# A change to a kernel

A Trainium2 kernel in raw Bass. Each change is traced through the code before it is run; then its result is given, and at the end why.

## The inputs

The reference program's inputs, by name, type and shape:

~~~text
L0_attn_a_x: float32 [8, 512, 128]
L0_attn_a_Wq: float32 [128, 128]
L0_attn_a_Wk: float32 [128, 32]
L0_attn_a_Wv: float32 [128, 32]
L0_attn_a_Wo: float32 [128, 128]
L0_attn_b_w_qkv: float32 [128, 3072]
L0_attn_b_w_out: float32 [1024, 128]
L0_attn_b_ln_g: float32 [128]
L0_attn_b_ln_b: float32 [128]
L0_attn_b_mem_beta: float32 [1, 16, 1, 1]
L0_ffn_gate_w: float32 [128, 8]
L0_ffn_gate_b: float32 [8]
L0_ffn_w1: float32 [8, 128, 512]
L0_ffn_b1: float32 [8, 512]
L0_ffn_w2: float32 [8, 512, 128]
L0_ffn_b2: float32 [8, 128]
L1_attn_a_W_in: float32 [128, 128]
L1_attn_a_b_in: float32 [128]
L1_attn_a_B_mat: float32 [128, 16]
L1_attn_a_C_mat: float32 [16, 128]
L1_attn_a_W_B: float32 [128, 128]
L1_attn_a_b_B: float32 [128]
L1_attn_a_W_D: float32 [128, 128]
L1_attn_a_b_D: float32 [128]
L1_attn_a_W_out: float32 [128, 128]
L1_attn_a_b_out: float32 [128]
L1_attn_a_W_ig: float32 [128, 16]
L1_attn_a_b_ig: float32 [16]
L1_attn_a_W_fg: float32 [128, 16]
L1_attn_a_b_fg: float32 [16]
L1_attn_a_gamma: float32 [128]
L1_attn_a_beta: float32 [128]
L1_attn_b_time_decay: float32 [128]
L1_attn_b_time_first: float32 [128]
L1_attn_b_time_mix_k: float32 [1, 1, 128]
L1_attn_b_time_mix_v: float32 [1, 1, 128]
L1_attn_b_time_mix_r: float32 [1, 1, 128]
L1_attn_b_W_key: float32 [128, 128]
L1_attn_b_W_value: float32 [128, 128]
L1_attn_b_W_receptance: float32 [128, 128]
L1_attn_b_W_output: float32 [128, 128]
L1_ffn_w_gate: int32 [384, 128]
L1_ffn_w_up: int32 [384, 128]
L1_ffn_w_down: int32 [128, 384]
~~~

## The kernel

This version passes the check below. Parts that the changes do not touch are left out, as marked.

~~~python
from contextlib import ExitStack
import math
import numpy as np
import concourse.bass as bass
from concourse import mybir
P = 128
B, T = 8, 512
N = B * T
F32, BF16 = mybir.dt.float32, mybir.dt.bfloat16
I32 = mybir.dt.int32
ALU, ACT, AX = mybir.AluOpType, mybir.ActivationFunctionType, mybir.AxisListType
HID = 384
HC = HID // P
FREE = 2
ONE = 1
def start_counters(nc, counters):
    with nc.Block() as block:
        @block.sync
        def _(sp):
            for counter in counters:
                sp.sem_inc(counter, ONE)
def batch(b):
    return bass.ds(b * T, T) if not isinstance(b, int) else slice(b * T, b * T + T)
# ... lines 24 to 81 left out
def tail_layer(nc, s, ctx, done, tag):
    counters = []
    def sem(name):
        counters.append(nc.alloc_semaphore(name=f"{tag}_{name}"))
        return counters[-1]
# ... lines 87 to 93 left out
    consts, folded, fold_kept, zeroed = sem("consts"), sem("folded"), sem("fold_kept"), sem("zeroed")
# ... lines 95 to 99 left out
    delta_ready, mixed, keys_ready, values_ready, recept_ready, v_kept, r_kept = (
# ... lines 101 to 103 left out
    parts, num_ready, den_part, den_ready, den_log, inv_ready, wkv_ready, wkv_out = (
        sem("parts"), sem("num_ready"), sem("den_part"), sem("den_ready"), sem("den_log"), sem("inv_ready"),
        sem("wkv_ready"), sem("wkv_out"))
    at = [0]
    def f32(n):
        a = at[0]
        at[0] += n
        return s.work[:, a:a + n]
    S = 16
# ... lines 113 to 115 left out
    xn = {SSM: f32(T), FFN1: f32(T), RWKV: xn_row[:, 1:T + 1], FFN2: f32(T)}
# ... lines 117 to 129 left out
    E = f32(4 * T).rearrange("p (n t) -> p n t", n=4)
# ... lines 131 to 133 left out
    turn = {SSM: 0, FFN1: 1, RWKV: 2, FFN2: 4}
# ... lines 135 to 167 left out
    bank_of = lambda *use: s.bank(slot[use] % 8)
# ... lines 169 to 188 left out
    if s.last:
        @block.sync
        def _(sp):
# ... lines 192 to 196 left out
    def _(pe):
# ... lines 198 to 202 left out
        def fold():
# ... lines 204 to 209 left out
            last = take("fold", 2)
# ... lines 211 to 300 left out
    def _(pool):
# ... lines 302 to 320 left out
    def _(act):
        def square(layer, b):
            act.wait_ge(centered[layer], ONE + b + 1)
            act.wait_ge(normed[layer], ONE + b)
            act.activation(r[layer], bank_of("center", layer, b), ACT.Square).then_inc(squared[layer], 1)
        def roots(layer, b):
            act.wait_ge(var_ready[layer], ONE + b + 1)
            act.activation(r[layer], bank_of("variance", layer, b), ACT.Ln, bias=s.eps[:, 0:1]).then_inc(logged[layer], 1)
            act.wait_ge(logged[layer], ONE + b + 1)
            act.activation(r[layer], r[layer], ACT.Exp, scale=-0.5).then_inc(rstd_ready[layer], 1)
        def keep_gates(b):
# ... lines 332 to 334 left out
            act.activation(ig, bank[0:S, :], ACT.Tanh, bias=half_b[0], scale=0.5).then_inc(gates_kept, 1)
            act.activation(fg, bank[32:32 + S, :], ACT.Tanh, bias=half_b[1], scale=0.5).then_inc(gates_kept, 1)
            act.activation(bx, bank[64:64 + S, :], ACT.Identity, bias=half_b[2], scale=0.5).then_inc(bx_kept, 1)
        def silu(layer, b):
            for c in range(HC):
                act.wait_ge(gate_ready[layer], ONE + HC * b + c + 1)
                act.wait_ge(h_ready[layer], ONE + HC * max(0, b - 1) + (c + 1 if b else 0))
                act.activation(sg[layer][:, c, :], bank_of("gate", layer, b, c), ACT.Silu).then_inc(silued[layer], 1)
        def keep_values(b):
            act.wait_ge(values_ready, ONE + b + 1)
            act.wait_ge(parts, ONE + 3 * b)
            act.activation(v, bank_of("values", b), ACT.Copy).then_inc(v_kept, 1)
        def keep_recept(b):
            act.wait_ge(recept_ready, ONE + b + 1)
            act.wait_ge(num_ready, ONE + b)
            act.activation(rec, bank_of("recept", b), ACT.Tanh, scale=0.5).then_inc(r_kept, 1)
        def tanh(b):
            act.wait_ge(pre_ready, ONE + b + 1)
            act.wait_ge(post_ready, ONE + b)
            act.activation(th, bank_of("pre", b), ACT.Tanh, bias=b_Df).then_inc(tanhed, 1)
# ... lines 355 to 358 left out
        def square2(b):
            act.wait_ge(post_ready, ONE + b + 1)
            act.wait_ge(scaled, ONE + b)
            act.activation(r2, bank_of("post", b), ACT.Square, bias=b_yc).then_inc(squared2, 1)
        def roots2(b):
            act.wait_ge(var2_ready, ONE + b + 1)
            act.activation(r2, bank_of("variance2", b), ACT.Ln, bias=s.eps[:, 0:1]).then_inc(logged2, 1)
# ... lines 366 to 407 left out
    def _(dve):
        def fold():
            dve.memset(gates_w, 0.0).then_inc(zeroed, 1)
            dve.memset(bx_w, 0.0).then_inc(zeroed, 1)
            dve.memset(hs, 0.0).then_inc(zeroed, 1)
# ... lines 413 to 416 left out
            dve.memset(negw_row, 0.0).then_inc(zeroed, 1)
            dve.wait_ge(zeroed, ONE + 4)
# ... lines 419 to 422 left out
            dve.tensor_scalar(negw_row, negw_row, w_pos, None, ALU.subtract).then_inc(zeroed, 1)
            dve.tensor_scalar(neg_w, w_pos, -1.0, None, ALU.mult).then_inc(zeroed, 1)
            dve.wait_ge(folded, ONE + 1)
            dve.tensor_copy(gates_w[:, 64:64 + S], bank_of("fold", 0)[:, 0:S]).then_inc(fold_kept, 1)
            dve.wait_ge(folded, ONE + 2)
            dve.tensor_copy(folds, bank_of("fold", 1)[:, 0:3 * P]).then_inc(fold_kept, 1)
            dve.wait_ge(folded, ONE + 3)
            last = bank_of("fold", 2)
            dve.tensor_copy(gates_f, last[:, 0:P]).then_inc(fold_kept, 1)
            dve.tensor_tensor(b_Df, last[:, P + 1:P + 2], s.b_D, ALU.add).then_inc(fold_kept, 1)
            dve.tensor_copy(b_yc, last[:, P + 2:P + 3]).then_inc(fold_kept, 1)
            dve.scalar_tensor_tensor(gates_b, last[:, P:P + 1], 0.0, s.b_gates, ALU.add, ALU.add).then_inc(fold_kept, 1)
            dve.wait_ge(fold_kept, ONE + 6)
            for n in range(3):
                last = dve.tensor_scalar(half_b[n], gates_b[32 * n:32 * n + S, :], 0.5, None, ALU.mult)
            last.then_inc(fold_kept, 1)
        def product(layer, b):
# ... lines 440 to 446 left out
            dve.tensor_tensor(xn[layer], bank_of("center", layer, b), r[layer], ALU.mult).then_inc(normed[layer], 1)
        def difference(b):
            dve.wait_ge(normed[RWKV], ONE + b + 1)
            dve.wait_ge(zeroed, ONE + 6)
            dve.tensor_tensor(delta, xn[RWKV], before_x, ALU.subtract).then_inc(delta_ready, 1)
# ... lines 452 to 465 left out
        def hidden(layer, b):
            for c in range(HC):
# ... lines 468 to 471 left out
                dve.tensor_tensor(h[layer][:, c, :], bank_of("up", layer, b, c), sg[layer][:, c, :], ALU.mult).then_inc(h_ready[layer], 1)
        def exponents_of(b):
# ... lines 474 to 480 left out
            dve.tensor_tensor(E[:, 0, :], k, now, ALU.subtract).then_inc(exponents, 1)
            dve.scalar_tensor_tensor(E[:, 1, :], before, neg_w, now, ALU.add, ALU.subtract).then_inc(exponents, 1)
            dve.wait_ge(peak_ready, ONE + b + 1)
            dve.scalar_tensor_tensor(E[:, 2, :], k, s.time_first, peak, ALU.add, ALU.subtract).then_inc(exponents, 1)
        def sums(b):
# ... lines 486 to 488 left out
            dve.wait_ge(v_kept, ONE + b + 1)
# ... lines 490 to 493 left out
        def numerator(b):
# ... lines 495 to 497 left out
            dve.tensor_tensor(peak, past, A[:, 0:T], ALU.mult).then_inc(parts, 1)
            dve.tensor_tensor(kv, own, v, ALU.mult).then_inc(parts, 1)
            dve.wait_ge(parts, ONE + 3 * b + 2)
            dve.tensor_tensor(peak, peak, kv, ALU.add).then_inc(parts, 1)
            dve.wait_ge(r_kept, ONE + b + 1)
            dve.wait_ge(parts, ONE + 3 * b + 3)
# ... lines 504 to 508 left out
        def add_wkv(b):
            dve.wait_ge(wkv_out, ONE + b + 1)
            dve.tensor_tensor(s.x[:, batch(b)], s.x[:, batch(b)], bank_of("wkv_out", b), ALU.add).then_inc(added[RWKV], 1)
        def add_down(layer, b):
            dve.wait_ge(down_ready[layer], ONE + b + 1)
            dve.tensor_tensor(s.x[:, batch(b)], s.x[:, batch(b)], bank_of("down", layer, b), ALU.add).then_inc(added[layer], 1)
        def add_ssm(b):
            dve.wait_ge(rstd2_ready, ONE + b + 1)
            dve.scalar_tensor_tensor(t_ssm, bank_of("post", b), b_yc, r2, ALU.add, ALU.mult).then_inc(scaled, 1)
            dve.wait_ge(scaled, ONE + b + 1)
            dve.wait_ge(beta_added, ONE + b + 1)
            dve.scalar_tensor_tensor(s.x[:, batch(b)], t_ssm, s.gamma, s.x[:, batch(b)], ALU.mult, ALU.add).then_inc(added[SSM], 1)
# ... lines 521 to 555 left out
                add_ssm(b[SSM])
            if on[RWKV]:
                quotient(b[RWKV])
            if on[FFN2]:
                add_down(FFN2, b[FFN2])
        dve.wait_ge(added[FFN2], ONE + B)
    return counters
# ... lines 563 to 569 stand in the diff
        counters.append(nc.alloc_semaphore(name=f"{tag}_{name}"))
# ... lines 571 to 578 stand in the diff
    def f32(n):
# ... lines 580 to 622 stand in the diff
        order = []
        for i in range(STEPS):
            for k in range(2):
                if i < MAXIMA:
                    order.append(("max", 2 * i + k))
                if 0 <= i - LAG < MAXIMA:
                    order.append(("exp", 2 * (i - LAG) + k))
        return order
    order = score_uses()
# ... lines 632 to 639 stand in the diff
    def _(sp):
        sp.dma_start(table, s.gqa_tables).then_inc(tables, 16)
        s.load_rest(sp)
        sp.wait_ge(tables, ONE + 16)
# ... lines 644 to 698 stand in the diff
                                   start=True, stop=True)
            elif name == "turn":
                pe.wait_ge(raw_ready, ONE + n + 1)
                for a in range(TILES):
                    mm = pe.transpose(misc[:, a * P:(a + 1) * P], raw[:, a * P:(a + 1) * P], s.ident)
            elif name == "back":
                pe.wait_ge(divided, ONE + 4 * n + 4)
                for a in range(TILES):
                    mm = pe.transpose(misc[:, a * P:(a + 1) * P], on[:, a, :, :].rearrange("p h d -> p (h d)"), s.ident)
            else:
                pe.wait_ge(o_kept, ONE + n + 1)
                mm = pe.matmul(misc, s.Wo, oT, start=True, stop=True)
            mm.then_inc(misc_ready, 1)
# ... lines 712 to 723 stand in the diff
                misc_work(*misc_use(i))
    @block.scalar
# ... lines 726 to 749 stand in the diff
        def keep_raw(Q):
            act.wait_ge(pv_ready, ONE + 4 * Q + 4)
            if Q:
                act.wait_ge(misc_ready, ONE + use["turn", Q - 1] + 1)
            act.activation(raw, pv, ACT.Copy).then_inc(raw_ready, 1)
        def keep_out(b):
            act.wait_ge(misc_ready, ONE + use["back", b] + 1)
            act.activation(oT, misc, ACT.Copy).then_inc(o_kept, 1)
            act.wait_ge(o_kept, ONE + b + 1)
# ... lines 759 to 764 stand in the diff
                    weights(2 * (i - LAG) + k)
            if i % 8 == (LAG + 8) % 8 and 0 <= i - LAG - 8 < MAXIMA:
                keep_raw((i - LAG - 8) // 8)
            if misc_use(i):
                name, n = misc_use(i)
                if name == "keys":
                    keep_keys(n)
                elif name == "queries":
                    keep_queries(n)
                elif name == "back":
                    keep_out(n)
    @block.vector
    def _(dve):
        dve.memset(mrow, 0.0).then_inc(zeroed, 1)
        dve.memset(vaug, 0.0).then_inc(zeroed, 1)
        dve.wait_ge(zeroed, ONE + 2)
# ... lines 781 to 799 stand in the diff
            dve.wait_ge(misc_ready, ONE + use["values", b] + 1)
            if b > 1:
                dve.wait_ge(pv_ready, ONE + 16 * (b - 1))
            dve.tensor_copy(vaug[:, b % 2, :, :, 0:HD],
                            misc[:, 0:TILES * 32].rearrange("p (n g d) -> p n g d", n=TILES, g=KV)).then_inc(v_kept, 1)
            dve.wait_ge(v_kept, ONE + b + 1)
            dve.sem_inc(misc_read, 1)
        def divide(Q):
            turned = misc.rearrange("p (n i c) -> p n i c", n=TILES, i=QUAD)
            q = Q % KV
            dve.wait_ge(misc_ready, ONE + use["turn", Q] + 1)
            dve.reciprocal(inv, turned[:, :, :, HD]).then_inc(inv_ready, 1)
# ... lines 812 to 818 stand in the diff
        def add_out(b):
            dve.wait_ge(misc_ready, ONE + use["out", b] + 1)
            dve.tensor_tensor(s.x[:, batch(b)], s.x[:, batch(b)], misc, ALU.add).then_inc(x_added, 1)
            dve.wait_ge(x_added, ONE + b + 1)
            dve.sem_inc(misc_read, 1)
        for i in range(STEPS):
# ... lines 825 to 830 stand in the diff
                    shift(n)
                elif name == "values":
                    keep_values(n)
                elif name == "turn":
                    divide(n)
                elif name == "out":
                    add_out(n)
# ... lines 838 to 845 left out
def infini_layer(nc, s, ctx, done, tag):
    counters = []
    def sem(name):
        counters.append(nc.alloc_semaphore(name=f"{tag}_{name}"))
        return counters[-1]
# ... lines 851 to 853 left out
    v_ready, v_kept = sem("v_ready"), sem("v_kept")
    scored, masked, row_max, shifted, sm_exp = (
        sem("scored"), sem("masked"), sem("row_max"), sem("shifted"), sem("sm_exp"))
    row_sum, row_inv, weight, weighed, turned = (
        sem("row_sum"), sem("row_inv"), sem("weight"), sem("weighed"), sem("turned"))
# ... lines 859 to 866 left out
    q_ready, o_kept, ot_ready, ot_kept, out_ready, x_added = (
        sem("q_ready"), sem("o_kept"), sem("ot_ready"), sem("ot_kept"), sem("out_ready"), sem("x_added"))
    at = [0]
    def f32(n):
        a = at[0]
        at[0] += n
        return s.work[:, a:a + n]
# ... lines 874 to 878 left out
    D = f32(2 * 512).rearrange("p (i s n) -> p i s n", i=2, s=2)
# ... lines 880 to 911 left out
    part = lambda g: slice(32 * g, 32 * g + 32)
# ... lines 913 to 955 left out
    def _(sp):
        for u in range(UNITS):
            for c in range(2):
# ... lines 959 to 962 left out
                for i in range(1 + c):
                    sp.wait_ge(d_ready, cnt(u, 4, 2 * c + i + 1))
                    for st in range(2):
                        for g in range(G):
                            sp.dma_start(dch[64 * st + 32 * i:64 * st + 32 * i + 32, 256 * g:256 * g + 256],
                                         D[part(g), i, st, :]).then_inc(moved, 16)
    @block.tensor
    def _(pe):
        norm_pe(pe, s, done)
        norm_pe(pe, s, done + B, again=True)
        pe.wait_ge(affine, ONE + B)
# ... lines 974 to 980 left out
        def take(*use):
            if place[use] >= 2:
                pe.wait_ge(*given_back(turns[place[use] - 2]))
            return turn_bank(*use)
        def values(u, n):
# ... lines 986 to 990 left out
        def scores(u, j, free):
# ... lines 992 to 998 left out
            mm.then_inc(scored, 1)
# ... lines 1000 to 1055 left out
        def inner_queries(u, c):
            pe.wait_ge(turned, cnt(u, 2, 2))
            pe.wait_ge(v_kept, cnt(u, 4, 4))
# ... lines 1059 to 1071 left out
            inner(PQ, u, c, QUERY, False).then_inc(q_ready, 1)
# ... lines 1073 to 1191 left out
    def _(act):
# ... lines 1193 to 1224 left out
        def second_half_placed(u):
            act.wait_ge(d_ready, cnt(u, 4, 2))
            act.wait_ge(state_ready, cntp(u, 7, chunk(u, 0)))
            for st in range(2):
                for g in range(G):
                    last = act.activation(dch[64 * st + 32:64 * st + 64, 256 * g:256 * g + 256], D[part(g), 1, st, :], ACT.Copy)
# ... lines 1231 to 1292 left out
    def _(pool):
        def rope(u, n):
# ... lines 1295 to 1303 left out
            else:
                if p > 1:
                    pool.wait_ge(scored, cnt(u, 2, 1))
                for e in range(2):
                    last = pool.tensor_tensor(kb[half(e), p % 2, :, e, :],
# ... lines 1309 to 1312 left out
        def shift(u, j):
# ... lines 1314 to 1341 left out
    def _(dve):
# ... lines 1343 to 1425 left out
        def turn(u, j):
# ... lines 1427 to 1450 left out
        def states_added(u, c):
# ... lines 1452 to 1454 left out
            for e in range(2):
                old = state[half(e), :, :, 64 * e:64 * e + 64]
                change = s.psum[half(e), KB:KB + 2, :].rearrange("p s (c n) -> p s c n", c=CH)
                if m:
                    last = dve.tensor_tensor(old, old, change, ALU.add)
                else:
                    last = dve.tensor_copy(old, change)
# ... lines 1462 to 1538 left out
E, MC = 8, 4
# ... lines 1540 to 1545 left out
def moe_layer(nc, s, ctx, done, tag):
    counters = []
    def sem(name):
        counters.append(nc.alloc_semaphore(name=f"{tag}_{name}"))
        return counters[-1]
# ... lines 1551 to 1555 left out
    turned, xt_ready, staged, up_ready = sem("turned"), sem("xt_ready"), sem("staged"), sem("up_ready")
# ... lines 1557 to 1559 left out
    at = [0]
    def f32(n):
        a = at[0]
        at[0] += n
        return s.work[:, a:a + n]
# ... lines 1565 to 1595 left out
    def _(sp):
# ... lines 1597 to 1599 left out
        with sp.Fori(0, TILES_MOE // 2) as pair:
            t = pair * 2
            for u in range(2):
                sp.wait_ge(turned, ONE + t)
# ... lines 1604 to 1606 left out
    def _(pe):
# ... lines 1608 to 1625 left out
        pe.wait_ge(tokens_scaled, ONE + B)
        with pe.Fori(0, TILES_MOE // 2) as pair:
            t = pair * 2
            for u in range(2):
# ... lines 1630 to 1633 left out
                mm.then_inc(turned, 1)
# ... lines 1635 to 1663 left out
    def _(pool):
# ... lines 1665 to 1685 left out
    def _(act):
# ... lines 1687 to 1689 left out
        with act.Fori(0, TILES_MOE // 2) as pair:
            t = pair * 2
            for u in range(2):
                act.wait_ge(down_ready, ONE + t + u)
                act.wait_ge(up_ready, ONE + t * MC + (u * MC + 2))
                for c in range(2):
                    act.activation(h[:, u, c, :], s.bank(2 + 2 * u)[:, c * R:(c + 1) * R], ACT.Relu,
                                   bias=own[:, u, B1 + c:B1 + c + 1]).then_inc(h_act, 1)
            for u in range(2):
                act.wait_ge(down_ready, ONE + t + (u + 2))
                act.wait_ge(back_ready, ONE + t)
                act.activation(yt[:, u, :], s.bank(6 + u)[:, 0:R], ACT.Identity, bias=own[:, u, B2:B2 + 1]).then_inc(yt_ready, 1)
            for u in range(2):
                act.wait_ge(back_ready, ONE + t + (u + 1))
                act.wait_ge(out_free, ONE + t)
                act.activation(tile_out[:, u, :], s.bank(6 + u)[:, R:2 * R], ACT.Copy).then_inc(y_ready, 1)
    @block.vector
    def _(dve):
# ... lines 1708 to 1719 left out
        dve.tensor_reduce(best, score, AX.X, ALU.max).then_inc(step, 1)
        after(2)
        dve.tensor_tensor(t0, score, wide(best), ALU.subtract).then_inc(step, 1)
        dve.wait_ge(exped, ONE + 1)
        after(3)
        dve.tensor_reduce(best, t0, AX.X, ALU.add).then_inc(step, 1)
# ... lines 1726 to 1730 left out
        for is_best, pool in ((first, score), (t1, t0)):
# ... lines 1732 to 1736 left out
            dve.tensor_reduce(best, pool, AX.X, ALU.max).then_inc(step, 1)
# ... lines 1738 to 1742 left out
            dve.tensor_reduce(best, is_best, AX.X, ALU.max).then_inc(step, 1)
# ... lines 1744 to 1753 left out
        dve.tensor_reduce(best, t1, AX.X, ALU.max).then_inc(step, 1)
# ... lines 1755 to 1760 left out
        dve.tensor_reduce(weight, t0, AX.X, ALU.add).then_inc(step, 1)
        after(n + 7)
        for b in range(B):
            if b == 4:
# ... lines 1765 to 1775 left out
                dve.tensor_reduce(tiles, filled.rearrange("p (e m) -> p e m", e=E), AX.X, ALU.add).then_inc(step, 1)
# ... lines 1777 to 1779 left out
                dve.tensor_tensor(first_row, tiles_upto, tiles, ALU.subtract).then_inc(step, 1)
                dve.tensor_tensor(upto, upto, total, ALU.subtract).then_inc(step, 1)
# ... lines 1782 to 1789 left out
                dve.tensor_reduce(row_f, t0, AX.X, ALU.add).then_inc(step, 1)
# ... lines 1791 to 1799 left out
        dve.tensor_reduce(owner_f, past.rearrange("p (t e) -> p t e", e=E), AX.X, ALU.add).then_inc(step, 1)
# ... lines 1801 to 1804 left out
        with dve.Fori(0, TILES_MOE // 2) as pair:
# ... lines 1806 to 1811 left out
            for u in range(2):
                dve.wait_ge(turned, ONE + t + (u + 1))
# ... lines 1814 to 1821 left out
        for b in range(B):
            dve.wait_ge(result_turned, ONE + b + 1)
            dve.tensor_tensor(s.x[:, batch(b)], s.x[:, batch(b)], s.bank(b % 6), ALU.add).then_inc(x_added, 1)
        dve.wait_ge(x_added, ONE + B)
    return counters
def _columns(sizes):
    at, out = 0, {}
    for name, n in sizes:
        out[name] = (at, at + n)
        at += n
    return out, at
WEIGHTS, WEIGHT_COLS = _columns(
    [("avg", P), ("cent", P), ("ident", P)]
    + [("w_qkv", 3 * CH * P), ("w_out", CH * P), ("ln_g", 1), ("ln_b", 1), ("mem_beta", 4)]
    + [("rope_cos", T), ("rope_sin", T), ("causal", SEG)]
    + [("Wv", 32), ("Wo", P)]
    + [(name, P) for name in ("W_inT", "W_BT", "W_D", "W_outT", "C_mat")] + [(name, 16) for name in ("W_ig", "W_fg", "B_mat")]
    + [(name, 1) for name in ("b_in", "b_B", "b_D", "b_out", "b_gates", "gamma", "beta")]
    + [(name, P) for name in ("W_key", "W_value", "W_receptance", "W_output")]
    + [(name, 1) for name in ("time_decay", "time_first", "mix_k", "mix_v", "mix_r")]
    + [("gate_w", E), ("gate_b", E), ("low_first", E), ("high_first", E), ("before", P), ("ramp", TILES_MOE)]
)
# ... lines 1844 to 1850 stand in the diff
            return ctx.enter_context(nc.sbuf_tensor(name, shape, dt))
        def sem(name):
            return ctx.enter_context(nc.semaphore("norm_" + name))
        w = sb("w", [P, WEIGHT_COLS])
        wf = sb("wf", [P, INT_COLS])
        weight = lambda name: w[:, WEIGHTS[name][0]:WEIGHTS[name][1]]
        integer = lambda name: wf[:, INTS[name][0]:INTS[name][1]]
        s = Shared()
        s.avg, s.cent, s.ident = weight("avg"), weight("cent"), weight("ident")
# ... lines 1860 to 1869 left out
        s.low_first, s.high_first, s.before, s.ramp = weight("low_first"), weight("high_first"), weight("before"), weight("ramp")
# ... lines 1871 to 1873 left out
        s.xn = sb("xn", [P, N])
# ... lines 1875 to 1892 left out
        consts = ctx.enter_context(nc.semaphore("consts"))
        s.stored = ctx.enter_context(nc.semaphore("stored"))
        start_counters(nc, norm_counters)
        with nc.Block() as block:
            @block.sync
            def _(sp):
# ... lines 1899 to 1902 left out
            def _(dve):
# ... lines 1904 to 1917 left out
        def dequantise(dve):
            dve.tensor_scalar(wf[:, :], wi, float(np.float32(1.0 / 127.0)), None, ALU.mult).then_inc(consts, 1)
            dve.wait_ge(consts, 2)
        s.load_rest, s.clear_rows, s.rest_there, s.dequantise = load_rest, clear_rows, rest_there, dequantise
        s.out = out
        done = 0
        for n, kind in enumerate(layers):
            s.last = n == len(layers) - 1
            with ExitStack() as own:
                counters = LAYERS[kind](nc, s, own, done, f"l{n}")
            nc.all_engine_barrier()
            nc.clear_and_free_semaphores(counters)
            nc.all_engine_barrier()
            done += 2 * B if kind == "infini" else B
LAYERS = {"tail": tail_layer, "gqa": gqa_layer, "infini": infini_layer,
          "moe": moe_layer}
# ... lines 1934 to 1949 stand in the diff
    angle = (np.arange(T, dtype=np.float32)[:, None] * freqs).astype(np.float32)
    feature = np.arange(P) % ID
    cos = np.cos(angle)[:, feature // 2].T
    sin = np.sin(angle)[:, feature // 2].T * np.where(feature % 2, 1.0, -1.0).astype(np.float32)[:, None]
    row, column = np.arange(P) % SEG, np.arange(SEG)
    causal = np.where(column[None, :] <= row[:, None], np.float32(0), np.float32(-1e30))
    return cos.astype(np.float32), sin.astype(np.float32), causal.astype(np.float32)
def lay_out(i):
    f = lambda name: np.asarray(i[name])
    x = np.ascontiguousarray(f("L0_attn_a_x").reshape(N, P).T)
    avg = np.full((P, P), 1.0 / P, np.float32)
    col = lambda a: np.concatenate([a.reshape(-1, 1), np.zeros((P - a.size, 1), a.dtype)])
    rows = lambda a: np.concatenate([a, np.zeros((P - a.shape[0], a.shape[1]), a.dtype)])
    parts = {"avg": avg, "cent": np.eye(P, dtype=np.float32) - avg, "ident": np.eye(P, dtype=np.float32)}
    parts["w_qkv"] = f("L0_attn_b_w_qkv")
    parts["w_out"] = f("L0_attn_b_w_out").reshape(CH, P, P).transpose(1, 0, 2).reshape(P, CH * P)
    parts["ln_g"], parts["ln_b"] = col(f("L0_attn_b_ln_g")), col(f("L0_attn_b_ln_b"))
    gate = f("L0_attn_b_mem_beta").reshape(2, G, 2).transpose(1, 0, 2).reshape(G, 1, 4)
    parts["mem_beta"] = np.broadcast_to(gate, (G, 32, 4)).reshape(P, 4)
    parts["rope_cos"], parts["rope_sin"], parts["causal"] = infini_constants()
    for name in ("Wv", "Wo"):
        parts[name] = f("L0_attn_a_" + name)
    for name in ("W_D", "W_ig", "W_fg", "B_mat"):
        parts[name] = f("L1_attn_a_" + name)
    for name in ("W_in", "W_B", "W_out"):
        parts[name + "T"] = f("L1_attn_a_" + name).T
    parts["C_mat"] = rows(f("L1_attn_a_C_mat"))
    for name in ("b_in", "b_B", "b_D", "b_out", "gamma", "beta"):
        parts[name] = col(f("L1_attn_a_" + name))
# ... lines 1979 to 1982 left out
        parts[name] = f("L1_attn_b_" + name).T
    for name in ("time_decay", "time_first"):
        parts[name] = col(f("L1_attn_b_" + name))
# ... lines 1986 to 1997 left out
        wd.T.reshape(HC, P, P).transpose(1, 0, 2).reshape(P, HID)], axis=1)
# ... lines 1999 to 2017 left out
~~~

## The check

Each version is built for the chip and then run in the instruction-level simulator with its race detector on. The run must end, and the outputs must be finite and agree with the reference within bounds. A version can fail by a data race, a semaphore race, a deadlock, NaN or inf, wrong values, a read of memory that it has not written, or a refusal by the build. The simulator fills memory that was never written with NaN and refuses most reads of bytes that still belong to an earlier tile. The race detector takes semaphore waits and drains, with what follows from them, as order. Queue order serves between TensorE's matmuls and transposes, except in the row-tile case below; on another engine it does not order a compute instruction's write after an earlier compute instruction's read, whatever the distance. It also counts as data races, when nothing orders them, two engines on one PSUM bank and 32-partition quadrant, reads included; two matmuls from different row tiles of one tiling mode into one bank and quadrant; and two Pool instructions in which different Q7 cores both read or both write the same 16 partitions, the cores being counted from each operand's start partition. A wait on an engine's compute instruction covers its earlier compute instructions. Most reads of SBUF or PSUM bytes last written under another tensor's name are refused, padding included.

## Change 1, to the kernel above

~~~diff
--- before.py
+++ after.py
@@ -563,7 +563,7 @@
 HEADS, KV, HD = 16, 4, 8
 QUAD = HEADS // KV
 TILES = T // P
-SLOPE_ROW, MAX_ROW = 2 * HD, 2 * HD + 1
+SLOPE_ROW, MAX_ROW = 3 * HD, 3 * HD + 3
 def gqa_layer(nc, s, ctx, done, tag):
     counters = []
     def sem(name):
@@ -571,8 +571,10 @@
         return counters[-1]
     tables, zeroed = sem("tables"), sem("zeroed")
     misc_ready, misc_read = sem("misc_ready"), sem("misc_read")
-    k_kept, k_ready, q_kept, q_shifted = sem("k_kept"), sem("k_ready"), sem("q_kept"), sem("q_shifted")
+    k_kept, k_parts, k_ready = sem("k_kept"), sem("k_parts"), sem("k_ready")
+    q_kept, q_parts, q_ready, q_shifted = sem("q_kept"), sem("q_parts"), sem("q_ready"), sem("q_shifted")
     scored, maxed, keyed, exped = sem("scored"), sem("maxed"), sem("keyed"), sem("exped")
+    max_parts = sem("max_parts")
     v_kept, pv_ready, raw_ready = sem("v_kept"), sem("pv_ready"), sem("raw_ready")
     inv_ready, divided, o_kept, x_added = sem("inv_ready"), sem("divided"), sem("o_kept"), sem("x_added")
     at = [0]
@@ -580,43 +582,54 @@
         a = at[0]
         at[0] += n
         return s.work[:, a:a + n]
+    def bf16(n):
+        return f32(n // 2).bitcast(BF16)
     table = f32(GQA_COLS)
     part_of = lambda name: table[:, GQA[name][0]:GQA[name][1]]
     Wq = part_of("Wq").rearrange("p (q n) -> p q n", q=KV)
-    Wk = part_of("Wk").rearrange("p (a n) -> p a n", a=2)
-    slopes, key_rows = part_of("slopes"), part_of("key_rows")
-    qop = f32(3 * T).rearrange("p (a t) -> p a t", a=3)
-    kop = f32(4 * T).rearrange("p (b a t) -> p b a t", b=2, a=2)
+    Wk, slopes, key_rows = part_of("Wk"), part_of("slopes"), part_of("key_rows")
+    q_high, q_mid, k_high, k_mid = (part_of("masks")[:, n:n + 1] for n in range(4))
+    ident_b = bf16(P)
+    q_raw, k_raw = f32(2 * T).rearrange("p (a t) -> p a t", a=2), f32(T)
+    q_rest, k_rest = f32(T), f32(T)
+    q_high_part, q_mid_part, k_high_part, k_mid_part = (bf16(T) for _ in range(4))
+    QBUF = 4
+    qop = bf16(QBUF * 2 * T).rearrange("p (a n t) -> p a n t", a=QBUF, n=2)
+    kop = bf16(2 * 2 * T).rearrange("p (b n t) -> p b n t", b=2, n=2)
     vaug = f32(2 * TILES * KV * 32).rearrange("p (b n g c) -> p b n g c", b=2, n=TILES, g=KV)
-    mrow = f32(2 * T).rearrange("p (a n c) -> p a n c", a=2, n=TILES)
+    mx = f32(2 * 16).rearrange("p (a n i) -> p a n i", a=2, n=TILES)
+    mrest = f32(16).rearrange("p (n i) -> p n i", n=TILES)
+    mrow = bf16(2 * T).rearrange("p (a n i c) -> p a n i c", a=2, n=TILES, i=QUAD)
     E = f32(2 * QUAD * T).rearrange("p (a i t) -> p a i t", a=2, i=QUAD)
     raw = f32(T)
     inv = f32(16).rearrange("p (n i) -> p n i", n=TILES)
     on = f32(T).rearrange("p (n h d) -> p n h d", n=TILES, h=HEADS)
+    on_by_quad = on.rearrange("p n (i q) d -> p n i q d", q=KV)
     oT = f32(T)
     assert at[0] <= s.work.shape[1]
     misc, pv = s.bank(7), s.bank(6)
     rows = lambda r: slice(32 * r, 32 * r + 32)
-    QUADS, LAG = B * KV, 11
+    QUADS, LAG = B * KV, 13
     MAXIMA = 8 * QUADS
-    STEPS = 8 * (QUADS - 1) + 25
+    STEPS = 8 * (QUADS - 1) + 29
     placed = {}
     for Q in range(QUADS):
-        placed[8 * Q + 8] = "shift", Q
-        placed[8 * Q + 20] = "turn", Q
-        if Q:
-            placed[8 * Q - 2] = "queries", Q
-        if Q % 2 == 0 and Q:
-            placed[8 * Q - 6] = "keys", Q // 2
+        last = Q == QUADS - 1
+        placed[8 * Q + 10] = "shift", Q
+        placed[8 * Q + 24] = "turn", Q
+        if Q > 1:
+            placed[8 * Q - 10] = "queries", Q
         if Q % KV == 0:
-            placed[8 * Q + 5] = "values", Q // KV
+            placed[8 * Q + 12] = "values", Q // KV
+            if Q:
+                placed[8 * Q - 12] = "keys", Q // KV
         if Q % KV == KV - 1:
-            placed[8 * Q + (26 if Q < QUADS - 1 else 22)] = "back", Q // KV
-            placed[8 * Q + (42 if Q < QUADS - 1 else 24)] = "out", Q // KV
-    assert len(placed) == 2 * QUADS + QUADS - 1 + 2 * B - 1 + 3 * B
+            placed[8 * Q + (26 if last else 36)] = "back", Q // KV
+            placed[8 * Q + (28 if last else 44)] = "out", Q // KV
+    assert len(placed) == 2 * QUADS + QUADS - 2 + B - 1 + 3 * B
     misc_use = placed.get
     use = {}
-    for name in [("keys", 0), ("queries", 0)] + [misc_use(i) for i in range(STEPS)]:
+    for name in [("keys", 0), ("queries", 0), ("queries", 1)] + [misc_use(i) for i in range(STEPS)]:
         if name:
             use[name] = len(use)
     def score_uses():
@@ -632,8 +645,7 @@
     RING = 6
     slot = {name: n for n, name in enumerate(order)}
     bank_of = lambda which, n: s.bank(slot[which, n] % RING)
-    max_head = lambda n: n // 2 % 2 * 2 + n % 2
-    exp_head = max_head
+    head = lambda n: n // 2 % 2 * 2 + n % 2
     start_counters(nc, counters)
     block = ctx.enter_context(nc.Block())
     @block.sync
@@ -644,55 +656,114 @@
     @block.gpsimd
     def _(pool):
         pool.wait_ge(tables, ONE + 16)
+        pool.wait_ge(zeroed, ONE + 4)
+        def key_operands(b):
+            high, mid = k_high_part, k_mid_part
+            pool.wait_ge(k_kept, ONE + b + 1)
+            pool.tensor_tensor(k_raw, k_raw, key_rows, ALU.add).then_inc(k_parts, 1)
+            pool.wait_ge(k_parts, ONE + 4 * b + 1)
+            pool.tensor_scalar(high, k_raw, k_high, None, ALU.mult).then_inc(k_parts, 1)
+            pool.wait_ge(k_parts, ONE + 4 * b + 2)
+            pool.tensor_tensor(k_rest, k_raw, high, ALU.subtract).then_inc(k_parts, 1)
+            pool.wait_ge(k_parts, ONE + 4 * b + 3)
+            if b > 1:
+                pool.wait_ge(keyed, ONE + 64 * (b - 1))
+            pool.tensor_copy(kop[:, b % 2, 0, :], k_rest).then_inc(k_ready, 1)
+            pool.wait_ge(k_ready, ONE + 2 * b + 1)
+            pool.tensor_scalar(mid, kop[:, b % 2, 0, :], k_mid, None, ALU.mult).then_inc(k_parts, 1)
+            pool.wait_ge(k_parts, ONE + 4 * b + 4)
+            pool.tensor_tensor(kop[:, b % 2, 1, :], k_rest, mid, ALU.subtract).then_inc(k_ready, 1)
+        def query_operands(Q):
+            high, mid = q_high_part, q_mid_part
+            pool.wait_ge(q_kept, ONE + Q + 1)
+            pool.tensor_scalar(high, q_raw[:, Q % 2, :], q_high, None, ALU.mult).then_inc(q_parts, 1)
+            pool.wait_ge(q_parts, ONE + 3 * Q + 1)
+            pool.tensor_tensor(q_rest, q_raw[:, Q % 2, :], high, ALU.subtract).then_inc(q_parts, 1)
+            pool.wait_ge(q_parts, ONE + 3 * Q + 2)
+            if Q >= QBUF:
+                pool.wait_ge(keyed, ONE + 16 * (Q - QBUF + 1))
+            pool.tensor_copy(qop[:, Q % QBUF, 0, :], q_rest).then_inc(q_ready, 1)
+            pool.wait_ge(q_ready, ONE + 2 * Q + 1)
+            pool.tensor_scalar(mid, qop[:, Q % QBUF, 0, :], q_mid, None, ALU.mult).then_inc(q_parts, 1)
+            pool.wait_ge(q_parts, ONE + 3 * Q + 3)
+            pool.tensor_tensor(qop[:, Q % QBUF, 1, :], q_rest, mid, ALU.subtract).then_inc(q_ready, 1)
+        def maximum_parts(Q):
+            high, mid, low = (mrow[:, Q % 2, :, :, MAX_ROW + n] for n in range(3))
+            pool.wait_ge(maxed, ONE + 16 * Q + 16)
+            if Q > 1:
+                pool.wait_ge(misc_ready, ONE + use["shift", Q - 2] + 1)
+            pool.tensor_copy(high, mx[:, Q % 2, :, :]).then_inc(max_parts, 1)
+            pool.wait_ge(max_parts, ONE + 4 * Q + 1)
+            pool.tensor_tensor(mrest, mx[:, Q % 2, :, :], high, ALU.subtract).then_inc(max_parts, 1)
+            pool.wait_ge(max_parts, ONE + 4 * Q + 2)
+            pool.tensor_copy(mid, mrest).then_inc(max_parts, 1)
+            pool.wait_ge(max_parts, ONE + 4 * Q + 3)
+            pool.tensor_tensor(low, mrest, mid, ALU.subtract).then_inc(max_parts, 1)
+        key_operands(0)
+        query_operands(0)
+        query_operands(1)
         s.clear_rows(pool)
-        for n in range(2 * B):
-            pool.wait_ge(k_kept, ONE + n + 1)
-            pool.tensor_tensor(kop[:, n // 2 % 2, n % 2, :], kop[:, n // 2 % 2, n % 2, :], key_rows, ALU.add).then_inc(k_ready, 1)
+        for i in range(STEPS):
+            if i % 8 == 0 and 0 < i <= MAXIMA:
+                maximum_parts(i // 8 - 1)
+            if misc_use(i):
+                name, n = misc_use(i)
+                if name == "keys":
+                    key_operands(n)
+                elif name == "queries":
+                    query_operands(n)
     @block.tensor
     def _(pe):
         norm_pe(pe, s, done)
         s.rest_there(pe)
         pe.wait_ge(tables, ONE + 16)
-        pe.wait_ge(zeroed, ONE + 3)
+        pe.wait_ge(zeroed, ONE + 4)
         def bank_free(which, n):
             if slot[which, n] >= RING:
                 user, m = order[slot[which, n] - RING]
                 pe.wait_ge(maxed if user == "max" else exped, ONE + m + 1)
-        def query_scores(n):
-            Q, r, qt = n // 16, max_head(n), n % 16 // 4
+        def query_scores(n, part):
+            Q, r, qt = n // 16, head(n), n % 16 // 4
             if n % 16 == 0:
-                pe.wait_ge(q_kept, ONE + Q + 1)
-                pe.wait_ge(k_ready, ONE + Q // 2 + 1)
-            bank_free("max", n)
-            pe.matmul(bank_of("max", n), qop[rows(r), Q % 3, qt * P:(qt + 1) * P], kop[rows(r), Q // 4 % 2, Q // 2 % 2, :],
-                      start=True, stop=True, tile_position=(32 * r, 0)).then_inc(scored, 1)
-        def key_scores(n):
-            Q, r, kt = n // 16, exp_head(n), n % 16 // 4
+                pe.wait_ge(q_ready, ONE + 2 * Q + part + 1)
+                pe.wait_ge(k_ready, ONE + 2 * (Q // KV) + part + 1)
+            if part == 0:
+                bank_free("max", n)
+            mm = pe.matmul(bank_of("max", n), qop[rows(r), Q % QBUF, part, qt * P:(qt + 1) * P], kop[rows(r), Q // KV % 2, part, :],
+                           start=part == 0, stop=part == 1, tile_position=(32 * r, 0))
+            if part == 1:
+                mm.then_inc(scored, 1)
+        def key_scores(n, part):
+            Q, r, kt = n // 16, head(n), n % 16 // 4
             if n % 16 == 0:
                 pe.wait_ge(q_shifted, ONE + Q + 1)
-            bank_free("exp", n)
-            pe.matmul(bank_of("exp", n), kop[rows(r), Q // 4 % 2, Q // 2 % 2, kt * P:(kt + 1) * P], qop[rows(r), Q % 3, :],
-                      start=True, stop=True, tile_position=(32 * r, 0)).then_inc(keyed, 1)
+            if part == 0:
+                bank_free("exp", n)
+            mm = pe.matmul(bank_of("exp", n), kop[rows(r), Q // KV % 2, part, kt * P:(kt + 1) * P], qop[rows(r), Q % QBUF, part, :],
+                           start=part == 0, stop=part == 1, tile_position=(32 * r, 0))
+            if part == 1:
+                mm.then_inc(keyed, 1)
         def weighed_values(n):
             Q, kt = n // 4, n % 4
             pe.wait_ge(exped, ONE + 4 * n + 4)
             if kt == 0:
                 pe.wait_ge(raw_ready, ONE + Q)
-                pe.wait_ge(v_kept, ONE + Q // 4 + 1)
+                pe.wait_ge(v_kept, ONE + Q // KV + 1)
             for i in range(QUAD):
-                mm = pe.matmul(pv[rows(i), :], vaug[:, Q // 4 % 2, kt, Q % 4, :], E[:, kt % 2, i, :],
+                mm = pe.matmul(pv[rows(i), :], vaug[:, Q // KV % 2, kt, i, :], E[:, kt % 2, i, :],
                                start=kt == 0, stop=kt == TILES - 1)
             mm.then_inc(pv_ready, 1)
         def misc_work(name, n):
             pe.wait_ge(misc_read, ONE + use[name, n])
             if name == "keys":
-                mm = pe.matmul(misc, Wk[:, n % 2, :], s.xn[:, batch(n // 2)], start=True, stop=True)
+                mm = pe.matmul(misc, Wk, s.xn[:, batch(n)], start=True, stop=True)
             elif name == "queries":
-                mm = pe.matmul(misc, Wq[:, n % 4, :], s.xn[:, batch(n // 4)], start=True, stop=True)
+                mm = pe.matmul(misc, Wq[:, n % KV, :], s.xn[:, batch(n // KV)], start=True, stop=True)
             elif name == "shift":
-                pe.wait_ge(maxed, ONE + 16 * n + 16)
+                pe.wait_ge(max_parts, ONE + 4 * n + 4)
                 for a in range(TILES):
-                    mm = pe.transpose(misc[:, a * P:(a + 1) * P], mrow[:, n % 2, a, :], s.ident)
+                    mm = pe.matmul(misc[:, a * P:(a + 1) * P], mrow[:, n % 2, a, :, :].rearrange("p i c -> p (i c)"), ident_b,
+                                   start=True, stop=True)
             elif name == "values":
                 for a in range(TILES):
                     mm = pe.matmul(misc[:, 32 * a:32 * a + 32], s.xn[:, n * T + a * P:n * T + (a + 1) * P], s.Wv,
@@ -712,12 +783,14 @@
         pe.wait_ge(s.normed, ONE + done + B)
         misc_work("keys", 0)
         misc_work("queries", 0)
+        misc_work("queries", 1)
         for i in range(STEPS):
-            for k in range(2):
-                if i < MAXIMA:
-                    query_scores(2 * i + k)
-                if 0 <= i - LAG < MAXIMA:
-                    key_scores(2 * (i - LAG) + k)
+            for part in range(2):
+                for k in range(2):
+                    if i < MAXIMA:
+                        query_scores(2 * i + k, part)
+                    if 0 <= i - LAG < MAXIMA:
+                        key_scores(2 * (i - LAG) + k, part)
             if (i - LAG) % 2 == 0 and 0 <= i - LAG - 2 < MAXIMA:
                 weighed_values((i - LAG - 2) // 2)
             if misc_use(i):
@@ -726,24 +799,23 @@
     def _(act):
         norm_act(act, s, done)
         act.wait_ge(tables, ONE + 16)
-        def keep_keys(n):
-            b, a = n // 2, n % 2
-            act.wait_ge(misc_ready, ONE + use["keys", n] + 1)
-            if b > 1:
-                act.wait_ge(keyed, ONE + 16 * (4 * (b - 2) + 2 * a + 2))
-            act.activation(kop[:, b % 2, a, :], misc, ACT.Copy).then_inc(k_kept, 1)
-            act.wait_ge(k_kept, ONE + n + 1)
+        def keep_keys(b):
+            act.wait_ge(misc_ready, ONE + use["keys", b] + 1)
+            if b:
+                act.wait_ge(k_parts, ONE + 4 * b - 1)
+            act.activation(k_raw, misc, ACT.Copy).then_inc(k_kept, 1)
+            act.wait_ge(k_kept, ONE + b + 1)
             act.sem_inc(misc_read, 1)
         def keep_queries(Q):
             act.wait_ge(misc_ready, ONE + use["queries", Q] + 1)
-            if Q > 2:
-                act.wait_ge(keyed, ONE + 16 * (Q - 2))
-            act.activation(qop[:, Q % 3, :], misc, ACT.Identity, bias=slopes[:, Q % 4:Q % 4 + 1],
+            if Q > 1:
+                act.wait_ge(q_parts, ONE + 3 * (Q - 2) + 2)
+            act.activation(q_raw[:, Q % 2, :], misc, ACT.Identity, bias=slopes[:, Q % KV:Q % KV + 1],
                            scale=HD ** -0.5).then_inc(q_kept, 1)
             act.wait_ge(q_kept, ONE + Q + 1)
             act.sem_inc(misc_read, 1)
         def weights(n):
-            Q, r, kt = n // 16, exp_head(n), n % 16 // 4
+            Q, r, kt = n // 16, head(n), n % 16 // 4
             act.wait_ge(keyed, ONE + n + 1)
             act.wait_ge(pv_ready, ONE + max(0, 4 * Q + kt - 1))
             act.activation(E[:, kt % 2, r, :], bank_of("exp", n), ACT.Exp).then_inc(exped, 1)
@@ -759,6 +831,7 @@
             act.sem_inc(misc_read, 1)
         keep_keys(0)
         keep_queries(0)
+        keep_queries(1)
         for i in range(STEPS):
             if 0 <= i - LAG < MAXIMA:
                 for k in range(2):
@@ -781,19 +854,18 @@
         dve.memset(vaug[:, :, :, :, HD:HD + 1], 1.0).then_inc(zeroed, 1)
         norm_dve(dve, s, done)
         s.rest_there(dve)
-        s.dequantise(dve)
-        dve.wait_ge(zeroed, ONE + 3)
+        dve.tensor_copy(ident_b, s.ident).then_inc(zeroed, 1)
+        dve.wait_ge(zeroed, ONE + 4)
         def maxima(n):
-            Q, r, qt = n // 16, max_head(n), n % 16 // 4
+            Q, r, qt = n // 16, head(n), n % 16 // 4
             if n % 16 == 0 and Q > 1:
-                dve.wait_ge(misc_ready, ONE + use["shift", Q - 2] + 1)
+                dve.wait_ge(max_parts, ONE + 4 * (Q - 1))
             dve.wait_ge(scored, ONE + n + 1)
-            dve.tensor_reduce(mrow[:, Q % 2, qt, 32 * r + MAX_ROW:32 * r + MAX_ROW + 1], bank_of("max", n), AX.X,
-                              ALU.max).then_inc(maxed, 1)
+            dve.tensor_reduce(mx[:, Q % 2, qt, r:r + 1], bank_of("max", n), AX.X, ALU.max).then_inc(maxed, 1)
         def shift(Q):
             dve.wait_ge(misc_ready, ONE + use["shift", Q] + 1)
             dve.wait_ge(scored, ONE + 16 * Q + 16)
-            dve.tensor_tensor(qop[:, Q % 3, :], qop[:, Q % 3, :], misc, ALU.subtract).then_inc(q_shifted, 1)
+            dve.tensor_tensor(qop[:, Q % QBUF, 1, :], qop[:, Q % QBUF, 1, :], misc, ALU.subtract).then_inc(q_shifted, 1)
             dve.wait_ge(q_shifted, ONE + Q + 1)
             dve.sem_inc(misc_read, 1)
         def keep_values(b):
@@ -812,7 +884,7 @@
             dve.wait_ge(inv_ready, ONE + Q + 1)
             if Q >= KV and q == 0:
                 dve.wait_ge(misc_ready, ONE + use["back", Q // KV - 1] + 1)
-            dve.tensor_tensor(on[:, :, q * QUAD:(q + 1) * QUAD, :], turned[:, :, :, 0:HD],
+            dve.tensor_tensor(on_by_quad[:, :, :, q, :], turned[:, :, :, 0:HD],
                               inv.unsqueeze(3).to_broadcast([P, TILES, QUAD, HD]), ALU.mult).then_inc(divided, 1)
             dve.wait_ge(divided, ONE + Q + 1)
             dve.sem_inc(misc_read, 1)
@@ -825,6 +897,8 @@
             if i < MAXIMA:
                 for k in range(2):
                     maxima(2 * i + k)
+            if i == 4:
+                s.dequantise(dve)
             if misc_use(i):
                 name, n = misc_use(i)
                 if name == "shift":
@@ -1844,7 +1918,7 @@
 INTS, INT_COLS = _columns([("wgate", HID), ("wup", HID), ("wdown", HID)])
 class Shared:
     pass
-GQA, GQA_COLS = _columns([("Wq", KV * P), ("Wk", 2 * P), ("slopes", KV), ("key_rows", T)])
+GQA, GQA_COLS = _columns([("Wq", KV * P), ("Wk", P), ("slopes", KV), ("masks", 4), ("key_rows", T)])
 def build(nc, x_in, weights, ints, gqa_tables, expert_w, out, layers):
     with ExitStack() as ctx:
         def sb(name, shape, dt=F32):
@@ -1934,16 +2008,25 @@
 def gqa_constants(Wq, Wk):
     start = 2.0 ** (-2.0 ** (-(math.log2(HEADS) - 3)))
     slope = np.array([start * start ** i for i in range(HEADS)], dtype=np.float32)
+    eight_bits = lambda a: (a.view(np.uint32) & np.uint32(0xFFFF0000)).view(np.float32)
+    high = eight_bits(slope)
+    mid = eight_bits(slope - high)
+    slope_parts = (high, mid, slope - high - mid)
     parts = {name: np.zeros((P, b - a), np.float32) for name, (a, b) in GQA.items()}
-    for q in range(KV):
-        for i in range(QUAD):
-            head, at = QUAD * q + i, 32 * i
-            parts["Wq"][:, q * P + at + q % 2 * HD:][:, 0:HD] = Wq[:, head * HD:(head + 1) * HD]
-            parts["Wk"][:, q // 2 * P + at + q % 2 * HD:][:, 0:HD] = Wk[:, q * HD:(q + 1) * HD]
-            parts["slopes"][at + SLOPE_ROW, q] = slope[head]
+    masks = parts["masks"]
     for i in range(QUAD):
-        parts["key_rows"][32 * i + SLOPE_ROW] = np.arange(T)
-        parts["key_rows"][32 * i + MAX_ROW] = 1
+        at = 32 * i
+        for c in range(3):
+            rows = slice(at + c * HD, at + (c + 1) * HD)
+            parts["Wk"][:, rows] = Wk[:, i * HD:(i + 1) * HD]
+            for q in range(KV):
+                parts["Wq"][:, q * P:(q + 1) * P][:, rows] = Wq[:, (QUAD * i + q) * HD:(QUAD * i + q + 1) * HD]
+            masks[rows] = ((0, 0, 1, 1), (0, 1, 0, 1), (1, 1, 0, 0))[c]
+            for q in range(KV):
+                parts["slopes"][at + SLOPE_ROW + c, q] = slope_parts[c][QUAD * i + q]
+            masks[at + SLOPE_ROW + c] = (0, 1, 0, 1)
+            parts["key_rows"][at + SLOPE_ROW + c] = np.arange(T) - T // 2
+            parts["key_rows"][at + MAX_ROW + c] = 1
     return np.concatenate([parts[name] for name in GQA], axis=1)
 def infini_constants():
     freqs = np.float32(10000.0) ** (-np.arange(0, ID, 2, dtype=np.float32) / np.float32(ID))
~~~

### Trace

1. The diff in order.
- SLOPE_ROW, MAX_ROW become 24 and 27.
- Semaphores k_parts, q_parts, q_ready, max_parts are added.
- `work` layout: bf16 ident_b, qop [4,2,512], kop [2,2,512], mrow; fp32 q_raw, k_raw, rests, mx, mrest.
- LAG 13, STEPS 277, new `placed` steps for misc (bank 7).
- Pool: key_operands, query_operands, maximum_parts; clear_rows comes later.
- PE: scores in two parts, `vaug[..., i, :]`, bf16 shift matmul, third prologue use.
- ACT: keep_keys and keep_queries write k_raw and q_raw.
- DVE: ident_b copy, maxima into mx, shift on qop part 1, divide through on_by_quad, dequantise at i == 4.
- Host: Wk, masks, slope parts, key rows.

2. Space. Columns: 1160 table, 64 ident_b, 1536 raws, 1024 rests, 1024 parts, 2048 qop, 1024 kop, 1024 vaug, 48 maxima, 512 mrow, 4096 E, 512+16+512+512. That is 15112 against 12564 before. The width of `s.work` is in lines left out, so the assert cannot be judged.

3. Is the split arithmetic right? Rows c=0,1,2 have masks (0,0,1,1), (0,1,0,1), (1,1,0,0). Part 0 gives q_h·k_m, q_h·k_h, q_m·k_h; part 1 gives q_h·k_l, q_m·k_m, q_l·k_h. Slope rows: mask (0,1,0,1) leaves slope_c and the key index in part 0 and zeros in part 1; indices -256..255 are exact in bf16. Max rows: the key side is 1 in both parts, the query side 0 until shift subtracts three maximum parts from part 1. The constant offset of the positions cancels in the softmax. The six products are the intended ones.

4. Head order. Tile i now holds group i and quad q holds head 4i+q: Wq uses `(QUAD * i + q)`, vaug uses `i`, and on_by_quad writes h = 4i+q. These agree.

5. PSUM groups. Step i opens four banks in part 0 and closes them in part 1, each bank with one row tile. Slots 4i..4i+3 modulo 6 are distinct, and part 0 of step i+1 waits for users in steps i-1 and i, whose part 1 is already issued. Each group has start on part 0 only, in its own bank, so the clearing of written-bits over a whole bank, which the Trainium skill's PSUM page describes, hits no open neighbour. The ring closes.

6. Pool reuse. Could k_rest of batch b+1 overwrite it before the last subtract of batch b has read it? Before that write Pool waits `k_parts, ONE + 4 * b + 1` for the new batch's add, a later Pool instruction than the subtract, so it is covered. high and mid follow in the same way. q_raw[Q%2]: ACT waits 3(Q-2)+2, the subtract that last reads it. k_raw: 4b-1 is the third increment of batch b-1, its last reader. mx: DVE waits 4(Q-1), all of Q-2 split. mrow: Pool waits for shift Q-2. qop[Q%4]: Pool waits for keyed 16(Q-3), all of Q-4. No race appears here.

7. Do the producers run in time? queries Q at step 8Q-10 need keyed of Q-4, finished at 13+8(Q-4)+7 = 8Q-12. keys b at 32b-12 need keyed 64(b-1), finished at 32b-20. shift Q at 8Q+10 needs Pool's step 8Q+8, and key scores start at 8Q+13. values b at 32b+12 precede the first weighed_values of the batch at 32b+15. turn Q at 8Q+24 follows keep_raw at 8Q+21. All hold.

8. Are the placed steps distinct? Modulo 8: shift 2, turn 0, queries 6. Modulo 32 the rest are values 12, keys 20, back 28, out 4. Last: back 274, turn 272, out 276 < 277. Count: 64+30+7+24 = 125, as the assert asks.

9. What changed between back and turn? Before, back for Q=3 stood at 24+26 = 50 and turn 4 at 32+20 = 52. Now back is at 24+36 = 60 and turn 4 at 32+24 = 56. divide keeps its wait: `if Q >= KV and q == 0: dve.wait_ge(misc_ready, ONE + use["back", Q // KV - 1] + 1)`. Does divide(4) then wait for a misc use that comes after its own?

10. Numbering the uses: keys0=0, queries0=1, queries1=2; steps 6..22 give 3..9 (queries4 at 22 is 9); 24 turn0=10, 26=11, 30=12, 32=13, 34=14, 38=15, 40=16, 42=17, 44=18, 46=19, 48 turn3=20, 50=21, 52=22, 54 queries8=23, 56 turn4=24, 58 shift6=25, 60 back0=26.
DVE in divide(4) first passes misc_ready >= 26, does the reciprocal, then waits for misc_ready >= 1+26+1 = 28. After turn4 the counter is 1+25 = 26.

11. Can PE bring it to 28? That needs shift6 and back0. misc_work begins with `pe.wait_ge(misc_read, ONE + use[name, n])`, so shift6 needs misc_read >= 26. misc_read is 1 plus 24 consumed uses (0 to 23) = 25; the 26th value comes from the `dve.sem_inc(misc_read, 1)` at the end of divide(4), behind the blocked wait. No other consumer can add it, since each one awaits its own later use. PE stops at step 58 and DVE in step 56; Pool and ACT then starve. The cycle is closed whatever the timing.

12. Is the wait avoided for Q=4? Q >= KV is 4 >= 4 and q = 0, so it is taken. It is also needed: back0 still has to read `on` when divide(4) would overwrite it.

13. Remaining places. Pool now waits for zeroed 4, which needs `s.rest_there(dve)`, before clear_rows. The bodies of rest_there and clear_rows, and where `wi` lives, are left out, so neither an earlier hang nor an overlap is claimed. The bf16 operands in SBUF for Pool, DVE and PE are legal, and the shift matmul pairs bf16 with bf16.

14. Weighing. The arithmetic and buffer reuse hold on the printed lines. The certain fault is the order turn 4 (step 56) before back 0 (step 60), with divide(4) waiting for back 0 while holding the misc bank. It comes before any output is written. The forecast is a deadlock between DVE and PE.

Verdict before the run: it deadlocks (chance of passing: 3 in 100).

### Result

The version deadlocked.

~~~text
DeadlockException: Deadlock detected!
simulate(): machine quiescent with 20 timeline(s) still parked — deadlock:
  Core 0: PE waits for DVE, DVE waits for PE.
  The program has branches, so an instruction said to be still to come may never run.
  Core 0: PE is stuck at I-1800 (Matmult, kernel.py:732): l0_maxed (Sem124) is 115 and must be >= 116. DVE I-7666 (TensorReduce, kernel.py:864) woul
~~~

## Trying a fix

Steps 9 to 11 found this. `l0_maxed` at 115 counts maxima 0 to 113, so DVE finished step 56's maxima and sits in `divide(4)`. PE needs 116 for `query_scores(117, 0)` in step 58, just before `misc_work("shift", 6)`. The message is cut inside PE's line, in the clause on DVE.

~~~diff
--- before.py
+++ after.py
@@ -625,5 +625,5 @@
                 placed[8 * Q - 12] = "keys", Q // KV
         if Q % KV == KV - 1:
-            placed[8 * Q + (26 if last else 36)] = "back", Q // KV
+            placed[8 * Q + (26 if last else 27)] = "back", Q // KV
             placed[8 * Q + (28 if last else 44)] = "out", Q // KV
     assert len(placed) == 2 * QUADS + QUADS - 2 + B - 1 + 3 * B
~~~

For `Q = 3`, back moves to step 51, after turn 3 at 48 and before turn 4 at 56, so `divide(4)` waits for an earlier use. Offset 28 would collide with keys. Offset 27 is odd and every other placed step is even, so the count stays 125. `oT` is safe because out of the previous batch precedes back. No space changes. The remaining risk is a later race or wrong value that the deadlock hid. Chance of passing: 86 in 100.

The patched version passed the check.

The run confirms that back 0 at step 51 ends the deadlock and that the offset 27 brings no race or wrong value the check can see; the patched version was not run on a chip. The patch cures the fault: every use keeps its wait, and the overwrite of `on` stays guarded. It gives up slack, since back now follows turn `Q` by 3 steps, not 12. The printed lines show no other place to mend.

## Why change 1 failed

Bank 7 has one user at a time, and its uses are served in the order of `use`. A consumer that must finish before the bank is given back may wait only for its own use and for uses numbered before it.

That rule comes from the code: a wait whose increment stands behind it in the cycle can never be met. In the starting kernel back 0 stood at step 50, before turn 4 at 52, which kept the wait in `divide(4)` harmless. A chip would hang too (not run); the Trainium skill's page on debugging hangs names unsatisfiable semaphore waits as a usual cause.

The trace in hindsight. The forecast before the run was right. Steps 9 to 12 decided it, and their counts hold.

Step 11 followed PE's stop in step 58 only to the `misc_read` wait of shift 6. The printed stop comes earlier in that step and belongs to the same cycle.

Step 5 is false in "Step i opens four banks" and "Slots 4i..4i+3": steps 0 to 12 and 256 to 268 open two banks, and from step 13 to 255 the slots start at 26+4(i-13), such as 202 at step 57. Its "waits for users in steps i-1 and i" is also false for most of the two-bank steps, where the ring's earlier user is three steps back, and for step 13, whose earlier users are in steps 10 and 11. Its conclusions, distinct banks and users whose part 1 is already issued, still hold.

Steps 2 and 13 left `s.work`'s width, `rest_there` and `clear_rows` open. The patched version leaves all three as they were and passed, so none of them held a second fault that the check sees.

To carry over. When the steps of work sharing one bank are moved, number the uses again and check that no consumer, before giving the bank back, waits for a use placed later than its own.
